# A change to a kernel

A Trainium2 kernel in raw Bass. Each change is traced through the code before it is run; then its result is given, and at the end why.

## The inputs

From the reference program:

~~~python
kernel_name = 'mk_lm_tower_d1_tok_ids1024_r4_bf1a18'
~~~

The reference program's inputs, by name, type and shape:

~~~text
x: int32 [4, 1024]
L0_tok_emb_table: float32 [50257, 256]
L0_attn_norm1_w: float32 [256]
L0_attn_norm1_b: float32 [256]
L0_attn_wq: float32 [256, 256]
L0_attn_bq: float32 [256]
L0_attn_wk: float32 [256, 256]
L0_attn_bk: float32 [256]
L0_attn_wv: float32 [256, 256]
L0_attn_bv: float32 [256]
L0_attn_wg: float32 [256, 256]
L0_attn_bg: float32 [256]
L0_attn_wo: float32 [256, 256]
L0_attn_bo: float32 [256]
L0_attn_gn_w: float32 [256]
L0_attn_gn_b: float32 [256]
L0_attn_norm2_w: float32 [256]
L0_attn_norm2_b: float32 [256]
L0_attn_w_in: float32 [256, 1364]
L0_attn_b_in: float32 [1364]
L0_attn_w_out: float32 [682, 256]
L0_attn_b_out: float32 [256]
L0_ffn_gate_w: float32 [256, 32]
L0_ffn_gate_b: float32 [32]
L0_ffn_w1: float32 [32, 256, 1024]
L0_ffn_b1: float32 [32, 1024]
L0_ffn_w2: float32 [32, 1024, 256]
L0_ffn_b2: float32 [32, 256]
~~~

## The kernel

This version passes the check below. Parts that the changes do not touch are left out, as marked.

~~~python
import concourse.bass as bass
from concourse import mybir
from contextlib import ExitStack
import numpy as np
f32 = mybir.dt.float32
bf16 = mybir.dt.bfloat16
i32 = mybir.dt.int32
u32 = mybir.dt.uint32
ALU = mybir.AluOpType
ACT = mybir.ActivationFunctionType
AX = mybir.AxisListType
P = 128
B, S, D = 4, 1024, 256
T = B * S
KD = D // P
H, HD = 16, 16
J = 4
GT = J * P
G = T // GT
HID = 682
NH = -(-HID // P)
HW = [min(P, HID - n * P) for n in range(NH)]
E, F, C = 32, 1024, 308
MF = F // P
SP_ = 104
SJ = 3
CP = SP_ * SJ
ROW = D + 2
EPS = 1e-5
DUMP = CP
V_N1W, V_N1B, V_BQ, V_BK, V_BG, V_GNW, V_GNB, V_N2W, V_N2B = range(0, 18, 2)
V_BU = 18
V_BGL = V_BU + NH
V_ALL = V_BGL + NH
K_PE = 0
K_Q = K_PE + 8 * D
K_K = K_Q + KD * P
K_BD = K_K + KD * P
K_CAUSAL = K_BD + KD * P
K_ID = K_CAUSAL + P
K_STRICT = K_ID + P
K_IOTA = K_STRICT + P
K_TOK = K_IOTA + E
K_PAR = K_TOK + 8
K_ALL = K_PAR + 2
# ... lines 46 to 58 left out
    same = (p[:, None] // HD == p[None, :] // HD)
# ... lines 60 to 70 left out
def build(nc, idx, emb, consts, empty, vecs, rows, wq, wk, wv, wg, wo, w_in, w_out, gate_w, gate_b, w1, b1, w2, b2,
          out, xe):
    ctx = ExitStack()
    with ctx:
        def sb(name, shape, dt=f32):
            return ctx.enter_context(nc.sbuf_tensor(name, shape, dt))
        def sem(name):
            return ctx.enter_context(nc.semaphore(name))
        const = sb("const", [P, K_ALL])
        vec = sb("vec", [P, V_ALL])
        row = sb("row", [P, 3, D])
        gb = sb("gb", [P, E])
        Wq, Wk, Wv, Wg, Wo = (sb(n, [P, KD, D]) for n in ("Wq", "Wk", "Wv", "Wg", "Wo"))
        Win = sb("Win", [P, KD, 2 * HID])
        Wout = sb("Wout", [P, NH, D])
        Gw = sb("Gw", [P, KD, E])
        strict = sb("strict", [P, P], bf16)
        ones = sb("ones", [P, P], bf16)
        half = sb("half", [P, 64])
        euler = sb("euler", [P, J])
        emptyrow = sb("emptyrow", [SP_, SJ * ROW])
        B1 = sb("B1", [P, E, MF])
        B2 = sb("B2", [P, E, KD])
        pe_tab = const[:, K_PE:K_Q].rearrange("p (c d) -> p c d", d=D)
        q_tab = const[:, K_Q:K_K].rearrange("p (m n) -> p m n", m=KD)
        k_tab = const[:, K_K:K_BD].rearrange("p (m n) -> p m n", m=KD)
        bd_tab = const[:, K_BD:K_CAUSAL]
        causal = const[:, K_CAUSAL:K_ID]
        ident = const[:, K_ID:K_STRICT]
# ... lines 100 to 107 left out
        qT = sb("qT", [P, KD, GT])
        kT = sb("kT", [P, KD, GT])
        kX = sb("kX", [P, 2, KD, GT])
        gateT = sb("gateT", [P, KD, GT])
        v = sb("v", [P, J, D])
        ktok = sb("ktok", [P, J, D])
        sm = sb("sm", [P, J, 4, P])
        state = sb("state", [P, KD * P])
# ... lines 116 to 123 left out
        prodT = sb("prodT", [P, NH, GT])
# ... lines 125 to 140 left out
        def tiny(n):
            off[0] += n
            return small[:, off[0] - n:off[0]]
        st_h, st_2, st_3 = (tiny(24).rearrange("p (j n) -> p j n", j=J) for _ in range(3))
        mv_h, mv_2, mv_3 = (tiny(8).rearrange("p (j n) -> p j n", j=J) for _ in range(3))
        ve_h, r1, va_h, r2, ve_2, r_2, ve_3, r_3, dl, ed, den, wt1 = (tiny(J) for _ in range(12))
        gsum, gvar, grst = (tiny(64) for _ in range(3))
        pos, slf, over = (tiny(J * 2) for _ in range(3))
        W1 = [sb(f"W1{n}", [P, KD, F]) for n in range(2)]
        W2 = [sb(f"W2{n}", [P, MF, D]) for n in range(2)]
        xr = [kX[0:SP_, n, :, :].rearrange("p k n -> p (k n)")[:, 0:SJ * ROW].rearrange("p (j n) -> p j n", j=SJ)
              for n in range(2)]
        xeT = [t[:, :, 0:CP] for t in (qT, kT)]
        heT = prodT[:, :, :].rearrange("p n t -> p (n t)")[:, 0:MF * CP].rearrange("p (m c) -> p m c", m=MF)
        yT = v[:, :, :].rearrange("p j d -> p (j d)")[:, 0:KD * CP].rearrange("p (k c) -> p k c", k=KD)
        yw = ktok[0:SP_, 0:SJ, :]
        bank = [ctx.enter_context(nc.psum_tensor(f"bank{n}", [P, 512], f32)) for n in range(8)]
        in_small, in_w, in_ffn, in_moe, in_empty = (sem(n) for n in ("in_small", "in_w", "in_ffn", "in_moe", "in_empty"))
        consts_set = sem("consts_set")
# ... lines 160 to 168 left out
        v_full, v_taken = sem("v_full"), sem("v_taken")
# ... lines 170 to 189 left out
        oacc_set, slot_set, wt_set = sem("oacc_set"), sem("slot_set"), sem("wt_set")
        scattered = sem("scattered")
        bn = sem("bn")
        w1_in = [sem(f"w1_in{n}") for n in range(2)]
        w2_in = [sem(f"w2_in{n}") for n in range(2)]
        xr_in = [sem(f"xr_in{n}") for n in range(2)]
        xeT_full, xeT_taken = sem("xeT_full"), sem("xeT_taken")
        h1_full, h1_taken = sem("h1_full"), sem("h1_taken")
        y_full, y_taken = sem("y_full"), sem("y_taken")
        yt_full, yt_taken = sem("yt_full"), sem("yt_taken")
        added = sem("added")
        block = ctx.enter_context(nc.Block())
        def wait(eng, s, n):
            if isinstance(n, int) and n <= 0:
                return
            eng.wait_ge(s, n)
        def wait_apart(eng, s, n):
            wait(eng, s, n)
            if not isinstance(n, int):
                eng.sem_inc(passed, 1)
        def steps(eng, step):
            step(0, 0, True, False, True, 0)
            with eng.Fori(0, (G - 2) // 2) as i:
                for r in range(2):
                    step(i * 2 + (1 + r), (1 + r) % 2, True, True, True, i + r)
            step(G - 1, 1, True, True, False, G // 2 - 1)
            step(G, 0, False, True, False, G // 2)
        def experts(eng, part):
            part(0, 0, True, False, 1)
            part(1, 1, False, False, 1)
            with eng.Fori(0, (E - 4) // 2) as i:
                for r in range(2):
                    part(i * 2 + (2 + r), r, False, False, i + 2)
            part(E - 2, 0, False, False, E // 2)
            part(E - 1, 1, False, True, E // 2)
        @block.sync
        def _(sp):
            sp.dma_start(const[:, :], consts).then_inc(in_small, 16)
            sp.dma_start(vec[:, :], vecs).then_inc(in_small, 16)
            sp.dma_start(row[:, :, :], rows.partition_broadcast(P)).then_inc(in_small, 16)
            sp.dma_start(gb[:, :], gate_b.partition_broadcast(P)).then_inc(in_small, 16)
            sp.dma_start(Gw[:, :, :], gate_w.rearrange("(k p) n -> p k n", p=P)).then_inc(in_small, 16)
            for dst, src in ((Wq, wq), (Wk, wk), (Wg, wg), (Wv, wv), (Wo, wo)):
                sp.dma_start(dst[:, :, :], src.rearrange("(k p) n -> p k n", p=P)).then_inc(in_w, 16)
            sp.dma_start(Win[:, :, :], w_in.rearrange("(k p) n -> p k n", p=P)).then_inc(in_ffn, 16)
            full = HID // P
            sp.dma_start(Wout[:, 0:full, :], w_out[0:full * P, :].rearrange("(k p) n -> p k n", p=P)).then_inc(in_ffn, 16)
            sp.dma_start(Wout[0:HID - full * P, full, :], w_out[full * P:HID, :]).then_inc(in_ffn, 16)
            sp.dma_start(emptyrow[:, :], empty.rearrange("p j n -> p (j n)")).then_inc(in_empty, 16)
            sp.wait_ge(in_empty, 16)
            sp.dma_start(xe.rearrange("(e p j) n -> p e (j n)", e=E, p=SP_),
                         emptyrow[:, :].unsqueeze(1).to_broadcast([SP_, E, SJ * ROW])).then_inc(slots_empty, 16)
            sp.dma_start(B1[:, :, :], b1).then_inc(in_moe, 16)
            sp.dma_start(B2[:, :, :], b2).then_inc(in_moe, 16)
            for n in range(2):
                sp.dma_start(W1[n][:, :, :], w1[n]).then_inc(w1_in[n], 16)
                sp.dma_start(W2[n][:, :, :], w2[n]).then_inc(w2_in[n], 16)
            out_g = out[0:T, :].rearrange("(g j p) d -> g p j d", j=J, p=P)
            def step(s, par, first, second, ahead, seq):
                if second:
                    wait(sp, hf_set, 2 * s)
                    sp.dma_start(out_g[s - 1], hf[:, :, :]).then_inc(out_done, 16)
            steps(sp, step)
            sp.dma_start(out[T:T + DUMP, :].rearrange("(p j) d -> p (j d)", p=SP_), emptyrow[:, 0:SJ * D]).then_inc(out_done, 16)
            sp.wait_ge(scattered, 16 * 2 * J * G)
            xe_e = xe.rearrange("(e p j) n -> e p j n", e=E, p=SP_)
            def part(e, b, first, last, n):
                if first:
                    for x in range(2):
                        sp.dma_start(xr[x], xe_e[x]).then_inc(xr_in[x], 16)
                    return
                if last:
                    return
                wait(sp, y_full, 2 * e)
                sp.dma_start(W1[1 - b][:, :, :], w1[e + 1]).then_inc(w1_in[1 - b], 16)
                sp.dma_start(W2[1 - b][:, :, :], w2[e + 1]).then_inc(w2_in[1 - b], 16)
                wait(sp, added, 16 * SJ * e)
                sp.dma_start(xr[1 - b], xe_e[e + 1]).then_inc(xr_in[1 - b], 16)
            experts(sp, part)
            sp.wait_ge(out_done, 16 * (G + 1))
        @block.gpsimd
        def _(pool):
            pool.memset(half[:, :], -0.5).then_inc(consts_set, 1)
            pool.memset(euler[:, :], float(np.e)).then_inc(consts_set, 1)
            pool.memset(ones[:, :], 1.0).then_inc(consts_set, 1)
            pool.memset(oacc[:, :], 0.0).then_inc(consts_set, 1)
            pool.wait_ge(consts_set, 4)
            pool.wait_ge(in_small, 16 * 5)
            def gather(g):
                wait_apart(pool, h_set, g)
                pool.dma_start(idxg[:, :], idx[g]).then_inc(idx_in, 16)
                wait_apart(pool, idx_in, 16 * (g + 1))
                for j in range(J):
                    pool.indirect_dma_start(emb_in[:, j, :], None, emb,
                                            bass.IndirectOffsetOnAxis(ap=idxg[:, j:j + 1], axis=0)).then_inc(emb_landed, 16)
            def head(g, par):
                wait_apart(pool, emb_landed, 16 * J * (g + 1))
                pool.tensor_tensor(hres[par][:, :, :], emb_in[:, :, :], pe_tab[:, J * par:J * par + J, :],
                                   ALU.add).then_inc(h_set, 1)
            def head_roots(g, par):
                wait_apart(pool, stats_h, g + 1)
# ... lines 291 to 301 left out
            def a_plus_bo(g, par):
                wait_apart(pool, an_set, g + 1)
                pool.tensor_tensor(a[par][:, :, :], a[par][:, :, :],
                                   row[:, 1, :].unsqueeze(1).to_broadcast([P, J, D]), ALU.add).then_inc(abo_set, 1)
# ... lines 306 to 309 left out
            def step(s, par, first, second, ahead, seq):
                p = s - 1
                if ahead:
                    gather(s + 1)
                if second:
                    wait_apart(pool, wo_taken, 2 * s)
                    wait_apart(pool, out_done, 16 * p)
                    wait_apart(pool, xt_set, p)
                    pool.tensor_tensor(hf[:, :, :], hres[1 - par][:, :, :], a[1 - par][:, :, :], ALU.add).then_inc(hx_add, 1)
                    wait_apart(pool, hx_add, s)
                    pool.tensor_tensor(hf[:, :, :], hf[:, :, :], row[:, 2, :].unsqueeze(1).to_broadcast([P, J, D]),
                                       ALU.add).then_inc(hx_set, 1)
                if ahead:
                    head(s + 1, 1 - par)
                    head_roots(s + 1, 1 - par)
                if first:
                    for n in range(2):
                        if n == 1 and ahead:
                            a_plus_bo(s + 1, 1 - par)
                        wait_apart(pool, gvar_set, 2 * s + n + 1)
                        gv = gvar[:, 32 * n:32 * n + 32]
                        pool.tensor_scalar(gv, gv, 1.0 / HD, EPS, ALU.mult, ALU.add).then_inc(gve_set, 1)
                        wait_apart(pool, gve_set, 2 * s + n + 1)
                        pool.tensor_tensor(grst[:, 32 * n:32 * n + 32], gv, half[:, 0:32], ALU.pow).then_inc(grst_set, 1)
                if second:
                    wait_apart(pool, stats_3, s)
                    pool.tensor_scalar(ve_3, mv_3[:, :, 1], EPS, None, ALU.add).then_inc(ve_3_set, 1)
                    wait_apart(pool, ve_3_set, s)
                    pool.tensor_tensor(r_3, ve_3, half[:, 0:J], ALU.pow).then_inc(r_3_set, 1)
                    wait_apart(pool, dl_set, s)
                    pool.tensor_tensor(ed, euler[:, :], dl, ALU.pow).then_inc(ed_set, 1)
                if first:
                    wait_apart(pool, stats_2, s + 1)
                    pool.tensor_scalar(ve_2, mv_2[:, :, 1], EPS, None, ALU.add).then_inc(ve_2_set, 1)
                    wait_apart(pool, ve_2_set, s + 1)
                    pool.tensor_tensor(r_2, ve_2, half[:, 0:J], ALU.pow).then_inc(r_2_set, 1)
                if second:
                    if isinstance(s, int) and s == 1:
                        pass
                    pool.wait_ge(slots_empty, 16)
                    wait_apart(pool, slot_set, s)
                    wait_apart(pool, wt_set, s)
                    for j in range(J):
                        for k in range(2):
                            pool.indirect_dma_start(
                                xe, bass.IndirectOffsetOnAxis(ap=slot[:, 2 * j + k:2 * j + k + 1], axis=0),
                                pl[:, j, k, :], None, bounds_check=E * CP - 1, oob_is_err=False).then_inc(scattered, 16)
            steps(pool, step)
            def part(e, b, first, last, n):
                if first:
                    pool.wait_ge(out_done, 16 * (G + 1))
                wait_apart(pool, added, 16 * SJ * e)
                for j in range(SJ):
                    if j == 0:
                        wait_apart(pool, yt_taken, 2 * (e + 1))
                    pool.indirect_dma_start(
                        out, bass.IndirectOffsetOnAxis(ap=xr[b][:, j, D:D + 1].bitcast(i32), axis=0),
                        yw[:, j, :], None, compute_op=ALU.add).then_inc(added, 16)
            experts(pool, part)
            pool.wait_ge(added, 16 * SJ * E)
        @block.scalar
        def _(act):
            act.wait_ge(in_small, 16 * 5)
            def vcol(n):
                return vec[:, n:n + 1]
            def normed(g, par):
                wait(act, a_set, g + 1)
                wait(act, r2_set, g + 1)
                for j in range(J):
                    last = act.activation(an[:, j, :], a[par][:, j, :], ACT.Copy, scale=r2[:, j:j + 1])
                last.then_inc(an_set, 1)
            def xT(g):
                for k in range(KD):
                    wait(act, xT_full, KD * g + k + 1)
                    act.activation(xnT[:, k, :], bank[6 + k][:, :], ACT.Identity,
                                   scale=vcol(V_N1W + k), bias=vcol(V_N1B + k)).then_inc(xT_taken, 1)
            normed(0, 0)
            xT(0)
            def step(s, par, first, second, ahead, seq):
                p = s - 1
                def u(j):
                    if not second:
                        return
                    wait(act, u_full, NH * p + j + 1)
                    wait(act, prod_set, NH * p + max(j - 1, 0))
                    w = HW[j]
                    act.activation(su[0:w, j % 2, :], bank[4][0:w, :], ACT.Silu,
                                   bias=vec[0:w, V_BU + j:V_BU + j + 1]).then_inc(u_taken, 1)
                def take_ret(c):
                    if not first:
                        return
                    wait(act, ret_full, J * s + c + 1)
                    if c == 0:
                        wait(act, gn_set, 2 * s)
                    act.activation(ret[:, c, :], bank[6][:, 0:D], ACT.Copy).then_inc(ret_taken, 1)
                def squares(n):
                    if not first:
                        return
                    wait(act, xc_set, 2 * s + n + 1)
                    wait(act, gvar_set, 2 * s + n)
                    act.activation(sq[:, :, :], ret[:, 2 * n:2 * n + 2, :], ACT.Square).then_inc(sq_set, 1)
# ... lines 411 to 442 left out
                if first:
                    for m in range(KD):
                        wait(act, gnT_full, KD * s + m + 1)
                        act.activation(gnT[:, m, :], bank[m][:, :], ACT.Identity,
                                       scale=vcol(V_GNW + m), bias=vcol(V_GNB + m)).then_inc(gnT_taken, 1)
                if second:
                    for k in range(KD):
                        wait(act, xtT_full, KD * p + k + 1)
                        act.activation(xtT[:, k, :], bank[4 + k][:, :], ACT.Copy).then_inc(xtT_taken, 1)
                if ahead:
                    xT(s + 1)
            steps(act, step)
            act.wait_ge(in_moe, 32)
            def part(e, b, first, last, n):
                def take_x(e, b):
                    for k in range(KD):
                        wait(act, xeT_full, KD * e + k + 1)
                        act.activation(xeT[b][:, k, :], bank[4 + k][:, 0:CP], ACT.Copy).then_inc(xeT_taken, 1)
                if first:
                    take_x(0, 0)
                for m in range(MF):
                    wait(act, h1_full, MF * e + m + 1)
                    if m == 0:
                        wait(act, y_full, KD * e)
                    act.activation(heT[:, m, :], bank[m % 2][:, 0:CP], ACT.Gelu,
                                   bias=B1_e(act, e, m)).then_inc(h1_taken, 1)
                if not last:
                    take_x(e + 1, 1 - b)
            def B1_e(act, e, m):
                return B1[:, :, :].rearrange("p e m -> p (e m)")[:, bass.ds(e * MF + m, 1)]
            experts(act, part)
        @block.vector
        def _(dve):
            dve.wait_ge(in_small, 16 * 5)
            dve.tensor_copy(strict[:, :], const[:, K_STRICT:K_IOTA]).then_inc(strict_set, 1)
            dve.tensor_copy(tokf[:, :], tok0).then_inc(strict_set, 1)
            dve.wait_ge(consts_set, 4)
            def stats(x, st, mv, done, n_bn):
                for j in range(J):
                    last = dve.bn_stats(st[:, j, :], x[:, j, :])
                last.then_inc(bn, 1)
                wait_apart(dve, bn, n_bn)
                for j in range(J):
                    last = dve.bn_aggr(mv[:, j, :], st[:, j, :])
                last.then_inc(done, 1)
            def bn_count(s, first, second, ahead, which):
                n = 1 + (3 * s - 1 if not (isinstance(s, int) and s == 0) else 0)
                if isinstance(s, int) and s == G:
                    n = 1 + 3 * s - 2
                order = [ahead, second, first]
                return n + sum(order[:which + 1])
            def head_stats(g, par, n_bn):
                wait(dve, h_set, g + 1)
                stats(hres[par], st_h, mv_h, stats_h, n_bn)
            def head_norm(g, par):
                wait(dve, r1_set, g + 1)
                wait(dve, hx_add, g - 1)
                for j in range(J):
                    last = dve.tensor_scalar(a[par][:, j, :], hres[par][:, j, :], mv_h[:, j, 0:1], r1[:, j:j + 1],
                                             ALU.subtract, ALU.mult)
                last.then_inc(a_set, 1)
            head_stats(0, 0, 1)
            head_norm(0, 0)
            def step(s, par, first, second, ahead, seq):
                p = s - 1
                def glu(j):
                    if not second:
                        return
                    w = HW[j]
                    wait(dve, g_full, NH * p + j + 1)
                    wait(dve, u_taken, NH * p + j + 1)
                    dve.scalar_tensor_tensor(prodT[0:w, j, :], bank[5][0:w, :], vec[0:w, V_BGL + j:V_BGL + j + 1],
                                             su[0:w, j % 2, :], ALU.add, ALU.mult).then_inc(prod_set, 1)
                def mask(c):
                    if not first:
                        return
                    for q in range(4):
                        wait(dve, sc_full, 16 * s + 4 * c + q + 1)
                        dve.tensor_tensor(sm[:, q, :, :], bank[q][:, :].rearrange("p (h n) -> p h n", h=4),
                                          causal.unsqueeze(1).to_broadcast([P, 4, P]), ALU.mult).then_inc(sc_masked, 1)
                def next_state(c):
                    if not first:
                        return
                    wait(dve, kv_full, J * s + c + 1)
                    if par == 0 and c == 0:
                        dve.tensor_tensor(state[:, :], bank[7][:, 0:D], bd_tab, ALU.mult).then_inc(state_set, 1)
                        return
                    dve.tensor_tensor(stmp[:, :], bank[7][:, 0:D], state[:, :], ALU.add).then_inc(kv_added, 1)
                    dve.wait_ge(kv_added, seq * 7 + (4 * par + c))
                    dve.tensor_tensor(state[:, :], stmp[:, :], bd_tab, ALU.mult).then_inc(state_set, 1)
                def gn_mean(n):
                    if not first:
                        return
                    r4 = ret[:, 2 * n:2 * n + 2, :].rearrange("p j (h d) -> p (j h) d", h=H)
                    gs = gsum[:, 32 * n:32 * n + 32]
                    wait(dve, ret_taken, J * s + 2 * n + 2)
                    dve.tensor_reduce(gs, r4, AX.X, ALU.add).then_inc(gsum_set, 1)
                    wait(dve, gsum_set, 2 * s + n + 1)
                    dve.scalar_tensor_tensor(r4, gs.unsqueeze(2).to_broadcast([P, 32, HD]), -1.0 / HD, r4,
                                             ALU.mult, ALU.add).then_inc(xc_set, 1)
                def gn_var(n):
                    if not first:
                        return
                    wait(dve, sq_set, 2 * s + n + 1)
                    if n == 0:
                        wait(dve, grst_set, 2 * s)
                    dve.tensor_reduce(gvar[:, 32 * n:32 * n + 32],
                                      sq[:, :, :].rearrange("p j (h d) -> p (j h) d", h=H), AX.X, ALU.add).then_inc(gvar_set, 1)
                if first:
                    for n in range(4):
                        w, m = n // 2, n % 2
                        wait(dve, qk_full, 4 * s + n + 1)
                        dve.scalar_tensor_tensor(
# ... lines 556 to 558 left out
                            (q_tab, k_tab)[w][:, m, :].unsqueeze(1).to_broadcast([P, J, P]),
                            ALU.add, ALU.mult).then_inc(qk_taken, 1)
                    for i in range(2):
                        wait(dve, v_full, 2 * s + i + 1)
                        dve.tensor_tensor(v[:, 2 * i:2 * i + 2, :], bank[i][:, :].rearrange("p (j d) -> p j d", j=2),
                                          row[:, 0, :].unsqueeze(1).to_broadcast([P, 2, D]), ALU.add).then_inc(v_taken, 1)
                glu(0)
                mask(0)
                glu(1)
# ... lines 568 to 612 left out
                def residual(i):
                    if not first:
                        return
                    wait(dve, abo_set, s + 1)
                    wait(dve, wo_full, 2 * s + i + 1)
                    dve.tensor_tensor(a[par][:, 2 * i:2 * i + 2, :], bank[2 + i][:, :].rearrange("p (j d) -> p j d", j=2),
                                      a[par][:, 2 * i:2 * i + 2, :], ALU.add).then_inc(wo_taken, 1)
# ... lines 620 to 646 left out
                if second:
# ... lines 648 to 666 left out
                    dve.scalar_tensor_tensor(slf, idf[:, :, :].rearrange("p j k -> p (j k)"), float(CP), pos,
                                             ALU.mult, ALU.add).then_inc(route, 1)
                    dve.tensor_scalar(over, pos, float(C), 1e6, ALU.is_ge, ALU.mult).then_inc(route, 1)
                    dve.wait_ge(route, 7 * p + 7)
                    dve.tensor_tensor(slot[:, :], slf, over, ALU.add).then_inc(slot_set, 1)
                if first:
                    wait(dve, r_2_set, s + 1)
# ... lines 674 to 676 left out
                    last.then_inc(x2n_set, 1)
            steps(dve, step)
            def part(e, b, first, last, n):
                def weighted(e, b):
                    wait(dve, added, 16 * SJ * e)
                    for n in range(2):
                        wait(dve, yt_full, 2 * e + n + 1)
                        for j in ((0, 1), (2,))[n]:
                            ins = dve.tensor_scalar(yw[:, j, :], bank[2 + n][0:SP_, (j % 2) * D:(j % 2 + 1) * D],
                                                    xr[b][:, j, D + 1:D + 2], None, ALU.mult)
                        ins.then_inc(yt_taken, 1)
                if not first:
                    weighted(e - 1, 1 - b)
                for k in range(KD):
                    wait(dve, y_full, KD * e + k + 1)
                    dve.tensor_scalar(yT[:, k, :], bank[6 + k][:, 0:CP],
                                      B2[:, :, :].rearrange("p e k -> p (e k)")[:, bass.ds(e * KD + k, 1)], None,
                                      ALU.add).then_inc(y_taken, 1)
                if last:
                    weighted(e, b)
            dve.wait_ge(in_moe, 32)
            experts(dve, part)
        @block.tensor
        def _(pe):
            pe.wait_ge(in_small, 16 * 5)
            pe.wait_ge(strict_set, 2)
            pe.wait_ge(consts_set, 4)
            def mm(o, l, r, start, stop, loose=False):
                return pe.matmul(o, l, r, start=start, stop=stop, skip_group_check=loose)
            def xT(g):
                wait(pe, an_set, g + 1)
                wait(pe, ret_taken, J * g)
                wait(pe, state_set, J * g)
                for k in range(KD):
                    for j in range(J):
                        last = pe.transpose(bank[6 + k][:, j * P:(j + 1) * P], an[:, j, k * P:(k + 1) * P], ident)
                    last.then_inc(xT_full, 1)
            xT(0)
            pe.wait_ge(in_w, 16 * 5)
            def step(s, par, first, second, ahead, seq):
                p = s - 1
                def glu(j):
                    if not second:
                        return
                    w = HW[j]
                    if j == 0:
                        wait(pe, x2T_taken, KD * s)
                        if first:
                            wait(pe, gate_taken, KD * (s + 1))
                        else:
                            wait(pe, lg_taken, p)
                            wait(pe, cnt_taken, p)
                    wait(pe, u_taken, NH * p + j)
                    for k in range(KD):
                        last = mm(bank[4][0:w, :], Win[:, k, j * P:j * P + w], x2T[:, k, :], k == 0, k == KD - 1)
                    last.then_inc(u_full, 1)
                    wait(pe, prod_set, NH * p + j)
                    for k in range(KD):
                        last = mm(bank[5][0:w, :], Win[:, k, HID + j * P:HID + j * P + w], x2T[:, k, :], k == 0, k == KD - 1)
                    last.then_inc(g_full, 1)
# ... lines 737 to 751 left out
                def chunk(c):
# ... lines 753 to 758 left out
                        for m in range(KD):
                            mm(bank[6][:, m * P:(m + 1) * P], qT[:, m, t], state[:, m * P:(m + 1) * P], m == 0, False, True)
                    for m in range(KD):
                        last = mm(bank[7][:, m * P:(m + 1) * P], ktok[:, c, m * P:(m + 1) * P], v[:, c, m * P:(m + 1) * P],
                                  True, True)
                    last.then_inc(kv_full, 1)
                    for q in range(4):
                        wait(pe, sc_masked, 16 * s + 4 * c + q + 1)
                        for n in range(4):
                            h = (n // 2) * 8 + 2 * q + n % 2
                            last = mm(bank[6][:, h * HD:(h + 1) * HD], sm[:, q, n, :], v[:, c, h * HD:(h + 1) * HD],
                                      empty_state and q == 0 and n == 0, q == 3 and n == 3, True)
                        if q == 3:
                            last.then_inc(ret_full, 1)
# ... lines 773 to 884 left out
            def chunk(c):
                chunk(c).then_inc(ret_full, 1)
            steps(pe, step)
            def part(e, b, first, last, n):
                def to_features(e, b, n):
                    wait(pe, xr_in[b], 16 * n)
                    wait(pe, xeT_taken, KD * e)
                    for k in range(KD):
                        for j in range(SJ):
                            ins = pe.transpose(bank[4 + k][:, j * SP_:(j + 1) * SP_], xr[b][:, j, k * P:(k + 1) * P],
                                               const[0:SP_, K_ID:K_ID + SP_])
                        ins.then_inc(xeT_full, 1)
                def to_tokens(e):
                    wait(pe, y_taken, KD * (e + 1))
                    wait(pe, yt_taken, 2 * e)
                    for n in range(2):
                        for j in ((0, 1), (2,))[n]:
                            for k in range(KD):
                                ins = pe.transpose(bank[2 + n][0:SP_, (j % 2) * D + k * P:(j % 2) * D + (k + 1) * P],
                                                   yT[:, k, j * SP_:(j + 1) * SP_], ident)
                        ins.then_inc(yt_full, 1)
                if first:
                    to_features(0, 0, 1)
                wait(pe, w1_in[b], 16 * n)
                wait(pe, xeT_taken, KD * (e + 1))
                for m in range(MF):
                    wait(pe, h1_taken, MF * e + m - 1)
                    for k in range(KD):
                        ins = mm(bank[m % 2][:, 0:CP], W1[b][:, k, m * P:(m + 1) * P], xeT[b][:, k, :], k == 0, k == KD - 1)
                    ins.then_inc(h1_full, 1)
                if not first:
                    to_tokens(e - 1)
                if not last:
                    to_features(e + 1, 1 - b, n if b == 0 else n + 1)
                wait(pe, w2_in[b], 16 * n)
                wait(pe, h1_taken, MF * (e + 1))
                for k in range(KD):
                    wait(pe, y_taken, KD * e)
                    for m in range(MF):
                        ins = mm(bank[6 + k][:, 0:CP], W2[b][:, m, k * P:(k + 1) * P], heT[:, m, :], m == 0, m == MF - 1)
                    ins.then_inc(y_full, 1)
                if last:
                    to_tokens(e)
            experts(pe, part)
def kernel(**x):
    import concourse.bacc as _bacc
    from concourse.bass_utils import run_bass_kernel_spmd as _run
    def get(name):
        return np.asarray(x[name])
    def columns(a, n):
        a = np.concatenate([a, np.zeros(n * P - a.shape[0], a.dtype)])
        return a.reshape(n, P).T
    A, M = "L0_attn_", "L0_ffn_"
# ... lines 938 to 956 left out
    args = [nc.dram_tensor(n, v.shape, mybir.dt.from_np(v.dtype), kind="ExternalInput").ap() for n, v in arrays.items()]
    out = nc.dram_tensor("out", [T + DUMP, D], f32, kind="ExternalOutput").ap()
    xe = nc.dram_tensor("xe", [E * CP, ROW], f32, kind="Internal").ap()
# ... lines 960 to 963 left out
~~~

## The check

Each version is built for the chip and then run in the instruction-level simulator with its race detector on. The run must end, and the outputs must be finite and agree with the reference within bounds. A version can fail by a data race, a semaphore race, a deadlock, NaN or inf, wrong values, a read of memory that it has not written, or a refusal by the build. The simulator fills memory that was never written with NaN and refuses most reads of bytes that still belong to an earlier tile.

## Change 1, to the kernel above

~~~diff
--- before.py
+++ after.py
@@ -3,6 +3,7 @@
 from contextlib import ExitStack
 import numpy as np
 f32 = mybir.dt.float32
+f32r = mybir.dt.float32r
 bf16 = mybir.dt.bfloat16
 i32 = mybir.dt.int32
 u32 = mybir.dt.uint32
@@ -72,14 +73,20 @@
           out, xe):
     ctx = ExitStack()
     with ctx:
+        place = [ctx]
         def sb(name, shape, dt=f32):
-            return ctx.enter_context(nc.sbuf_tensor(name, shape, dt))
+            return place[-1].enter_context(nc.sbuf_tensor(name, shape, dt))
         def sem(name):
             return ctx.enter_context(nc.semaphore(name))
         const = sb("const", [P, K_ALL])
         vec = sb("vec", [P, V_ALL])
         row = sb("row", [P, 3, D])
         gb = sb("gb", [P, E])
+        B1 = sb("B1", [P, E, MF])
+        B2 = sb("B2", [P, E, KD])
+        W1 = sb("W1", [P, KD, F])
+        W2 = sb("W2", [P, MF, D])
+        place.append(ExitStack())
         Wq, Wk, Wv, Wg, Wo = (sb(n, [P, KD, D]) for n in ("Wq", "Wk", "Wv", "Wg", "Wo"))
         Win = sb("Win", [P, KD, 2 * HID])
         Wout = sb("Wout", [P, NH, D])
@@ -89,8 +96,6 @@
         half = sb("half", [P, 64])
         euler = sb("euler", [P, J])
         emptyrow = sb("emptyrow", [SP_, SJ * ROW])
-        B1 = sb("B1", [P, E, MF])
-        B2 = sb("B2", [P, E, KD])
         pe_tab = const[:, K_PE:K_Q].rearrange("p (c d) -> p c d", d=D)
         q_tab = const[:, K_Q:K_K].rearrange("p (m n) -> p m n", m=KD)
         k_tab = const[:, K_K:K_BD].rearrange("p (m n) -> p m n", m=KD)
@@ -109,7 +114,7 @@
         kT = sb("kT", [P, KD, GT])
         kX = sb("kX", [P, 2, KD, GT])
         gateT = sb("gateT", [P, KD, GT])
-        v = sb("v", [P, J, D])
+        vz = sb("vz", [P, J, H * 4 * HD])
         ktok = sb("ktok", [P, J, D])
         sm = sb("sm", [P, J, 4, P])
         state = sb("state", [P, KD * P])
@@ -146,14 +151,17 @@
         ve_h, r1, va_h, r2, ve_2, r_2, ve_3, r_3, dl, ed, den, wt1 = (tiny(J) for _ in range(12))
         gsum, gvar, grst = (tiny(64) for _ in range(3))
         pos, slf, over = (tiny(J * 2) for _ in range(3))
-        W1 = [sb(f"W1{n}", [P, KD, F]) for n in range(2)]
-        W2 = [sb(f"W2{n}", [P, MF, D]) for n in range(2)]
-        xr = [kX[0:SP_, n, :, :].rearrange("p k n -> p (k n)")[:, 0:SJ * ROW].rearrange("p (j n) -> p j n", j=SJ)
-              for n in range(2)]
-        xeT = [t[:, :, 0:CP] for t in (qT, kT)]
-        heT = prodT[:, :, :].rearrange("p n t -> p (n t)")[:, 0:MF * CP].rearrange("p (m c) -> p m c", m=MF)
-        yT = v[:, :, :].rearrange("p j d -> p (j d)")[:, 0:KD * CP].rearrange("p (k c) -> p k c", k=KD)
-        yw = ktok[0:SP_, 0:SJ, :]
+        place.pop().close()
+        place.append(ctx.enter_context(ExitStack()))
+        W1h, W1l = (sb(n, [P, KD, F], f32r) for n in ("W1h", "W1l"))
+        W2h, W2l = (sb(n, [P, MF, D], f32r) for n in ("W2h", "W2l"))
+        xr = [sb(f"xr{n}", [SP_, SJ, ROW]) for n in range(2)]
+        meta = [sb(f"meta{n}", [SP_, SJ, 2]) for n in range(2)]
+        xeh, xel = (sb(n, [P, KD, CP], f32r) for n in ("xeh", "xel"))
+        he = sb("he", [P, 2, CP])
+        heh, hel = (sb(n, [P, MF, CP], f32r) for n in ("heh", "hel"))
+        yT = sb("yT", [P, KD, CP])
+        yw = sb("yw", [SP_, SJ, D])
         bank = [ctx.enter_context(nc.psum_tensor(f"bank{n}", [P, 512], f32)) for n in range(8)]
         in_small, in_w, in_ffn, in_moe, in_empty = (sem(n) for n in ("in_small", "in_w", "in_ffn", "in_moe", "in_empty"))
         consts_set = sem("consts_set")
@@ -190,10 +198,13 @@
         oacc_set, slot_set, wt_set = sem("oacc_set"), sem("slot_set"), sem("wt_set")
         scattered = sem("scattered")
         bn = sem("bn")
-        w1_in = [sem(f"w1_in{n}") for n in range(2)]
-        w2_in = [sem(f"w2_in{n}") for n in range(2)]
+        w1_in, w2_in = sem("w1_in"), sem("w2_in")
+        w1h_set, w1l_set = sem("w1h_set"), sem("w1l_set")
+        w2h_set, w2l_set = sem("w2h_set"), sem("w2l_set")
+        meta_set = sem("meta_set")
+        heh_set, hel_set = sem("heh_set"), sem("hel_set")
         xr_in = [sem(f"xr_in{n}") for n in range(2)]
-        xeT_full, xeT_taken = sem("xeT_full"), sem("xeT_taken")
+        xeT_full, xeh_set, xel_set = sem("xeT_full"), sem("xeh_set"), sem("xel_set")
         h1_full, h1_taken = sem("h1_full"), sem("h1_taken")
         y_full, y_taken = sem("y_full"), sem("y_taken")
         yt_full, yt_taken = sem("yt_full"), sem("yt_taken")
@@ -207,6 +218,9 @@
             wait(eng, s, n)
             if not isinstance(n, int):
                 eng.sem_inc(passed, 1)
+        def own_columns(j, g, n):
+            whole = vz[:, j, g * 256:g * 256 + 16]
+            return bass.AP(whole.tensor, whole.offset, [list(whole.ap[0]), [256, n], [4 * HD + HD, 4], [1, HD]])
         def steps(eng, step):
             step(0, 0, True, False, True, 0)
             with eng.Fori(0, (G - 2) // 2) as i:
@@ -241,9 +255,8 @@
                          emptyrow[:, :].unsqueeze(1).to_broadcast([SP_, E, SJ * ROW])).then_inc(slots_empty, 16)
             sp.dma_start(B1[:, :, :], b1).then_inc(in_moe, 16)
             sp.dma_start(B2[:, :, :], b2).then_inc(in_moe, 16)
-            for n in range(2):
-                sp.dma_start(W1[n][:, :, :], w1[n]).then_inc(w1_in[n], 16)
-                sp.dma_start(W2[n][:, :, :], w2[n]).then_inc(w2_in[n], 16)
+            sp.dma_start(W1[:, :, :], w1[0]).then_inc(w1_in, 16)
+            sp.dma_start(W2[:, :, :], w2[0]).then_inc(w2_in, 16)
             out_g = out[0:T, :].rearrange("(g j p) d -> g p j d", j=J, p=P)
             def step(s, par, first, second, ahead, seq):
                 if second:
@@ -255,16 +268,17 @@
             xe_e = xe.rearrange("(e p j) n -> e p j n", e=E, p=SP_)
             def part(e, b, first, last, n):
                 if first:
-                    for x in range(2):
-                        sp.dma_start(xr[x], xe_e[x]).then_inc(xr_in[x], 16)
-                    return
+                    sp.dma_start(xr[0][:, :, :], xe_e[0]).then_inc(xr_in[0], 16)
                 if last:
                     return
-                wait(sp, y_full, 2 * e)
-                sp.dma_start(W1[1 - b][:, :, :], w1[e + 1]).then_inc(w1_in[1 - b], 16)
-                sp.dma_start(W2[1 - b][:, :, :], w2[e + 1]).then_inc(w2_in[1 - b], 16)
-                wait(sp, added, 16 * SJ * e)
-                sp.dma_start(xr[1 - b], xe_e[e + 1]).then_inc(xr_in[1 - b], 16)
+                if not first:
+                    wait(sp, xeT_full, KD * e)
+                    wait(sp, meta_set, e)
+                sp.dma_start(xr[1 - b][:, :, :], xe_e[e + 1]).then_inc(xr_in[1 - b], 16)
+                wait(sp, w1l_set, KD * (e + 1))
+                sp.dma_start(W1[:, :, :], w1[e + 1]).then_inc(w1_in, 16)
+                wait(sp, w2l_set, KD * (e + 1))
+                sp.dma_start(W2[:, :, :], w2[e + 1]).then_inc(w2_in, 16)
             experts(sp, part)
             sp.wait_ge(out_done, 16 * (G + 1))
         @block.gpsimd
@@ -273,7 +287,8 @@
             pool.memset(euler[:, :], float(np.e)).then_inc(consts_set, 1)
             pool.memset(ones[:, :], 1.0).then_inc(consts_set, 1)
             pool.memset(oacc[:, :], 0.0).then_inc(consts_set, 1)
-            pool.wait_ge(consts_set, 4)
+            pool.memset(vz[:, :, :], 0.0).then_inc(consts_set, 1)
+            pool.wait_ge(consts_set, 5)
             pool.wait_ge(in_small, 16 * 5)
             def gather(g):
                 wait_apart(pool, h_set, g)
@@ -358,12 +373,14 @@
             def part(e, b, first, last, n):
                 if first:
                     pool.wait_ge(out_done, 16 * (G + 1))
+                wait_apart(pool, xr_in[b], 16 * n)
                 wait_apart(pool, added, 16 * SJ * e)
+                pool.tensor_copy(meta[b][:, :, :], xr[b][:, :, D:ROW]).then_inc(meta_set, 1)
+                wait_apart(pool, meta_set, e + 1)
+                wait_apart(pool, yt_taken, SJ * (e + 1))
                 for j in range(SJ):
-                    if j == 0:
-                        wait_apart(pool, yt_taken, 2 * (e + 1))
                     pool.indirect_dma_start(
-                        out, bass.IndirectOffsetOnAxis(ap=xr[b][:, j, D:D + 1].bitcast(i32), axis=0),
+                        out, bass.IndirectOffsetOnAxis(ap=meta[b][:, j, 0:1].bitcast(i32), axis=0),
                         yw[:, j, :], None, compute_op=ALU.add).then_inc(added, 16)
             experts(pool, part)
             pool.wait_ge(added, 16 * SJ * E)
@@ -454,21 +471,45 @@
             steps(act, step)
             act.wait_ge(in_moe, 32)
             def part(e, b, first, last, n):
-                def take_x(e, b):
+                def xe_high(e):
                     for k in range(KD):
                         wait(act, xeT_full, KD * e + k + 1)
-                        act.activation(xeT[b][:, k, :], bank[4 + k][:, 0:CP], ACT.Copy).then_inc(xeT_taken, 1)
-                if first:
-                    take_x(0, 0)
+                        act.activation(xeh[:, k, :], bank[4 + k][:, 0:CP], ACT.Copy).then_inc(xeh_set, 1)
+                def w1_high(e):
+                    wait(act, w1_in, 16 * (e + 1))
+                    wait(act, h1_full, MF * e)
+                    for k in range(KD):
+                        act.activation(W1h[:, k, :], W1[:, k, :], ACT.Copy).then_inc(w1h_set, 1)
+                def w2_high(e, k):
+                    if k == 0:
+                        wait(act, w2_in, 16 * (e + 1))
+                        wait(act, y_full, KD * e)
+                    act.activation(W2h[:, 4 * k:4 * k + 4, :], W2[:, 4 * k:4 * k + 4, :], ACT.Copy).then_inc(w2h_set, 1)
+                def weighted(e, b):
+                    wait(act, added, 16 * SJ * e)
+                    wait(act, meta_set, e + 1)
+                    for j in range(SJ):
+                        wait(act, yt_full, SJ * e + j + 1)
+                        act.activation(yw[:, j, :], bank[4 + j // 2][0:SP_, (j % 2) * D:(j % 2 + 1) * D], ACT.Copy,
+                                       scale=meta[b][:, j, 1:2]).then_inc(yt_taken, 1)
+                if first:
+                    xe_high(0)
+                    w1_high(0)
                 for m in range(MF):
                     wait(act, h1_full, MF * e + m + 1)
-                    if m == 0:
-                        wait(act, y_full, KD * e)
-                    act.activation(heT[:, m, :], bank[m % 2][:, 0:CP], ACT.Gelu,
-                                   bias=B1_e(act, e, m)).then_inc(h1_taken, 1)
+                    wait(act, hel_set, MF * e + m - 1 if m > 1 or not first else 0)
+                    act.activation(he[:, m % 2, :], bank[m % 4][:, 0:CP], ACT.Gelu,
+                                   bias=B1_col(e, m)).then_inc(h1_taken, 1)
+                    if m == 1 or m == 3:
+                        w2_high(e, m // 2)
+                    if m == 5 and not first:
+                        weighted(e - 1, 1 - b)
                 if not last:
-                    take_x(e + 1, 1 - b)
-            def B1_e(act, e, m):
+                    xe_high(e + 1)
+                    w1_high(e + 1)
+                else:
+                    weighted(e, b)
+            def B1_col(e, m):
                 return B1[:, :, :].rearrange("p e m -> p (e m)")[:, bass.ds(e * MF + m, 1)]
             experts(act, part)
         @block.vector
@@ -476,7 +517,7 @@
             dve.wait_ge(in_small, 16 * 5)
             dve.tensor_copy(strict[:, :], const[:, K_STRICT:K_IOTA]).then_inc(strict_set, 1)
             dve.tensor_copy(tokf[:, :], tok0).then_inc(strict_set, 1)
-            dve.wait_ge(consts_set, 4)
+            dve.wait_ge(consts_set, 5)
             def stats(x, st, mv, done, n_bn):
                 for j in range(J):
                     last = dve.bn_stats(st[:, j, :], x[:, j, :])
@@ -560,8 +601,11 @@
                             ALU.add, ALU.mult).then_inc(qk_taken, 1)
                     for i in range(2):
                         wait(dve, v_full, 2 * s + i + 1)
-                        dve.tensor_tensor(v[:, 2 * i:2 * i + 2, :], bank[i][:, :].rearrange("p (j d) -> p j d", j=2),
-                                          row[:, 0, :].unsqueeze(1).to_broadcast([P, 2, D]), ALU.add).then_inc(v_taken, 1)
+                        for jj in range(2):
+                            last = dve.tensor_tensor(own_columns(2 * i + jj, 0, 4),
+                                                     bank[i][:, jj * D:(jj + 1) * D].rearrange("p (g r d) -> p g r d", g=4, r=4),
+                                                     row[:, 0, :].rearrange("p (g r d) -> p g r d", g=4, r=4), ALU.add)
+                        last.then_inc(v_taken, 1)
                 glu(0)
                 mask(0)
                 glu(1)
@@ -677,30 +721,47 @@
                     last.then_inc(x2n_set, 1)
             steps(dve, step)
             def part(e, b, first, last, n):
-                def weighted(e, b):
-                    wait(dve, added, 16 * SJ * e)
-                    for n in range(2):
-                        wait(dve, yt_full, 2 * e + n + 1)
-                        for j in ((0, 1), (2,))[n]:
-                            ins = dve.tensor_scalar(yw[:, j, :], bank[2 + n][0:SP_, (j % 2) * D:(j % 2 + 1) * D],
-                                                    xr[b][:, j, D + 1:D + 2], None, ALU.mult)
-                        ins.then_inc(yt_taken, 1)
-                if not first:
-                    weighted(e - 1, 1 - b)
+                def xe_low(e):
+                    for k in range(KD):
+                        wait(dve, xeh_set, KD * e + k + 1)
+                        dve.tensor_tensor(xel[:, k, :], bank[4 + k][:, 0:CP], xeh[:, k, :].bitcast(f32),
+                                          ALU.subtract).then_inc(xel_set, 1)
+                def w1_low(e):
+                    for k in range(KD):
+                        wait(dve, w1h_set, KD * e + k + 1)
+                        dve.tensor_tensor(W1l[:, k, :], W1[:, k, :], W1h[:, k, :].bitcast(f32),
+                                          ALU.subtract).then_inc(w1l_set, 1)
+                def w2_low(e, k):
+                    wait(dve, w2h_set, KD * e + k + 1)
+                    t = slice(4 * k, 4 * k + 4)
+                    dve.tensor_tensor(W2l[:, t, :], W2[:, t, :], W2h[:, t, :].bitcast(f32), ALU.subtract).then_inc(w2l_set, 1)
+                if first:
+                    xe_low(0)
+                    w1_low(0)
+                for m in range(MF):
+                    wait(dve, h1_taken, MF * e + m + 1)
+                    dve.tensor_copy(heh[:, m, :], he[:, m % 2, :]).then_inc(heh_set, 1)
+                    wait(dve, heh_set, MF * e + m + 1)
+                    dve.tensor_tensor(hel[:, m, :], he[:, m % 2, :], heh[:, m, :].bitcast(f32), ALU.subtract).then_inc(hel_set, 1)
+                    if m == 2 or m == 4:
+                        w2_low(e, m // 2 - 1)
+                if not last:
+                    xe_low(e + 1)
+                    w1_low(e + 1)
                 for k in range(KD):
                     wait(dve, y_full, KD * e + k + 1)
+                    if k == 0:
+                        wait(dve, yt_full, SJ * e)
                     dve.tensor_scalar(yT[:, k, :], bank[6 + k][:, 0:CP],
                                       B2[:, :, :].rearrange("p e k -> p (e k)")[:, bass.ds(e * KD + k, 1)], None,
                                       ALU.add).then_inc(y_taken, 1)
-                if last:
-                    weighted(e, b)
             dve.wait_ge(in_moe, 32)
             experts(dve, part)
         @block.tensor
         def _(pe):
             pe.wait_ge(in_small, 16 * 5)
             pe.wait_ge(strict_set, 2)
-            pe.wait_ge(consts_set, 4)
+            pe.wait_ge(consts_set, 5)
             def mm(o, l, r, start, stop, loose=False):
                 return pe.matmul(o, l, r, start=start, stop=stop, skip_group_check=loose)
             def xT(g):
@@ -759,14 +820,14 @@
                         for m in range(KD):
                             mm(bank[6][:, m * P:(m + 1) * P], qT[:, m, t], state[:, m * P:(m + 1) * P], m == 0, False, True)
                     for m in range(KD):
-                        last = mm(bank[7][:, m * P:(m + 1) * P], ktok[:, c, m * P:(m + 1) * P], v[:, c, m * P:(m + 1) * P],
+                        last = mm(bank[7][:, m * P:(m + 1) * P], ktok[:, c, m * P:(m + 1) * P], own_columns(c, 2 * m, 2),
                                   True, True)
                     last.then_inc(kv_full, 1)
                     for q in range(4):
                         wait(pe, sc_masked, 16 * s + 4 * c + q + 1)
                         for n in range(4):
                             h = (n // 2) * 8 + 2 * q + n % 2
-                            last = mm(bank[6][:, h * HD:(h + 1) * HD], sm[:, q, n, :], v[:, c, h * HD:(h + 1) * HD],
+                            last = mm(bank[6][:, h // 4 * 64:h // 4 * 64 + 64], sm[:, q, n, :], vz[:, c, h * 64:h * 64 + 64],
                                       empty_state and q == 0 and n == 0, q == 3 and n == 3, True)
                         if q == 3:
                             last.then_inc(ret_full, 1)
@@ -888,7 +949,7 @@
             def part(e, b, first, last, n):
                 def to_features(e, b, n):
                     wait(pe, xr_in[b], 16 * n)
-                    wait(pe, xeT_taken, KD * e)
+                    wait(pe, yt_taken, SJ * (e - 1) if not first or e else 0)
                     for k in range(KD):
                         for j in range(SJ):
                             ins = pe.transpose(bank[4 + k][:, j * SP_:(j + 1) * SP_], xr[b][:, j, k * P:(k + 1) * P],
@@ -896,33 +957,41 @@
                         ins.then_inc(xeT_full, 1)
                 def to_tokens(e):
                     wait(pe, y_taken, KD * (e + 1))
-                    wait(pe, yt_taken, 2 * e)
-                    for n in range(2):
-                        for j in ((0, 1), (2,))[n]:
-                            for k in range(KD):
-                                ins = pe.transpose(bank[2 + n][0:SP_, (j % 2) * D + k * P:(j % 2) * D + (k + 1) * P],
-                                                   yT[:, k, j * SP_:(j + 1) * SP_], ident)
+                    wait(pe, xel_set, KD * (e + 2) if not last or not same(e) else KD * E)
+                    for j in range(SJ):
+                        for k in range(KD):
+                            ins = pe.transpose(bank[4 + j // 2][0:SP_, (j % 2) * D + k * P:(j % 2) * D + (k + 1) * P],
+                                               yT[:, k, j * SP_:(j + 1) * SP_], ident)
                         ins.then_inc(yt_full, 1)
+                def same(x):
+                    return isinstance(x, int) and x == E - 1
+                def product(o, high, low, n, steps):
+                    for k in range(steps):
+                        n(k)
+                        (ah, bh), (al, bl) = high(k), low(k)
+                        for t, (x, y) in enumerate(((ah, bh), (ah, bl), (al, bh))):
+                            ins = mm(o, x, y, k == 0 and t == 0, k == steps - 1 and t == 2)
+                    return ins
                 if first:
                     to_features(0, 0, 1)
-                wait(pe, w1_in[b], 16 * n)
-                wait(pe, xeT_taken, KD * (e + 1))
+                wait(pe, w1l_set, KD * (e + 1))
+                wait(pe, xel_set, KD * (e + 1))
                 for m in range(MF):
-                    wait(pe, h1_taken, MF * e + m - 1)
-                    for k in range(KD):
-                        ins = mm(bank[m % 2][:, 0:CP], W1[b][:, k, m * P:(m + 1) * P], xeT[b][:, k, :], k == 0, k == KD - 1)
-                    ins.then_inc(h1_full, 1)
-                if not first:
-                    to_tokens(e - 1)
+                    wait(pe, h1_taken, MF * e + m - 3 if m > 3 or not first else 0)
+                    t = slice(m * P, (m + 1) * P)
+                    product(bank[m % 4][:, 0:CP], lambda k: (W1h[:, k, t], xeh[:, k, :]),
+                            lambda k: (W1l[:, k, t], xel[:, k, :]), lambda k: None, KD).then_inc(h1_full, 1)
+                    if m == 3 and not first:
+                        to_tokens(e - 1)
                 if not last:
                     to_features(e + 1, 1 - b, n if b == 0 else n + 1)
-                wait(pe, w2_in[b], 16 * n)
-                wait(pe, h1_taken, MF * (e + 1))
+                wait(pe, w2l_set, KD * (e + 1))
                 for k in range(KD):
+                    t = slice(k * P, (k + 1) * P)
                     wait(pe, y_taken, KD * e)
-                    for m in range(MF):
-                        ins = mm(bank[6 + k][:, 0:CP], W2[b][:, m, k * P:(k + 1) * P], heT[:, m, :], m == 0, m == MF - 1)
-                    ins.then_inc(y_full, 1)
+                    product(bank[6 + k][:, 0:CP], lambda m: (W2h[:, m, t], heh[:, m, :]),
+                            lambda m: (W2l[:, m, t], hel[:, m, :]),
+                            lambda m: wait(pe, hel_set, MF * e + m + 1) if k == 0 else None, MF).then_inc(y_full, 1)
                 if last:
                     to_tokens(e)
             experts(pe, part)
~~~

### Trace

1. The diff, in order.
- `f32r` is added. `sb` allocates from `place[-1]`.
- B1, B2 and single W1, W2 move to the permanent area; a nested stack holds Wq through the step buffers.
- `v` becomes `vz` [P, 4, 1024].
- `place.pop().close()` frees the step buffers. W1h/W1l, W2h/W2l, xr, meta, xeh/xel, he, heh/hel, yT, yw are allocated after it.
- Semaphores: single w1_in/w2_in; new w1h/w1l, w2h/w2l, meta, heh/hel, xeh/xel sets.
- `own_columns` is added for vz.
- SP reorders the expert loads.
- Pool clears vz (consts_set 5) and copies meta.
- ACT makes the high parts xeh, W1h and W2h and takes over `weighted`; DVE makes heh and the low parts.
- PE: vz operands, three-term products, `to_tokens` in banks 4 and 5 with one yt_full per j.

2. vz. `own_columns(j, g, n)` starts at g*256 with steps 256, 80, 1. Head h=4g+r lands at h*64+r*16, inside its own 64-column block, since 4*HD+HD=80. Chunk's matmul for head h writes columns h//4*64 to +64: zeros everywhere except the head's 16 columns. Only the first matmul has start, and adding zeros to neighbours is harmless. Memset precedes use: DVE and PE both wait for consts_set 5, and exactly five memsets increment it. The [2,4,16] moving operand is 128 elements, matching 128 output columns. Values hold.

3. Expert counters, e=0. SP loads xr[0], then xr[1], then waits w1l_set 2 before reloading W1. ACT: xeT_full 1 and 2, then W1h after w1_in 16. DVE: xel, W1l. PE needs w1l_set 2 and xel_set 2, then runs m=0..3 freely on banks 0..3, and m=4 needs h1_taken 1. ACT at m=2 needs hel_set 1. DVE supplies it. w2_high at m=1 and 3, w2_low at m=2 and 4. PE's y product needs w2l_set 2. All are reachable.

4. e=1 and e=2. At e=1 SP waits xeT_full 2 and meta_set 1, then overwrites xr[0] with expert 2; PE's transposes and the Pool's copy have both read it. `to_features(2, 0, n+1)` waits xr_in[0] 32, which is the second load. `to_features(2)` waits yt_taken 3: ACT's `weighted(0)` at m=5 of part 1. PE's m=5 needs h1_taken 8+2, so there is no cycle. For e=2, i=0, n=2: correct. For e=30 and 31, n=16: correct. No deadlock shows.

5. Reuse of he, heh, xeh, W1h. he[m%2] is rewritten after hel_set 8e+m-1, which covers m-2. `w1_high(e+1)` waits h1_full 8(e+1), so PE has finished with W1h, and PE's own w1l wait covers DVE's read. heh of expert e+1 is written after h1_taken of that expert; PE reached that h1 after issuing expert e's y product, whose matmuls complete in program order. These close.

6. Do the new tensors overlay first-phase bytes still in use? Offsets from the start of the closed area: Wq..Wo 10240, Win 10912, Wout 6144, Gw 8192, ending at 35488; strict 256, ones 256, half 256, euler 16; emptyrow from 36272 to 39368 (padding would shift this slightly). New: four weights of 8192 take 0 to 32768; xr0 32768 to 35864; xr1 35864 to 38960. So xr1 overlies emptyrow.

7. Who still reads emptyrow? SP issues `out[T:T + DUMP, :] ... emptyrow[:, 0:SJ * D]` with out_done. Next comes `sp.wait_ge(scattered, ...)`, which does not count that DMA. In part 0 SP then issues the load of xr[1] immediately. The only waits for out_done 16*(G+1) are the Pool's in its part and SP's at the very end; neither precedes this load. On the DMA engines, the Trainium skill says two DMAs on one queue are not ordered across the 16 engines and the completion semaphore is the ordering available. A WAR between the dump's read and xr1's write therefore has no edge. Real time leaves a long gap, since step G's routing and scatters intervene, and a detector may grant same-queue order to reads. In the old code xr lay over kX, so this overlap is new.

8. The last hf store also lacks a wait by ACT and DVE before they write the new tensors, but hf's place is in left-out lines, so no verdict rests on it.

9. PSUM banks in `to_tokens`/`weighted`. The new PE loop over j puts j=0 and j=1 both in bank 4 and increments yt_full after each j. The old code incremented once per bank. ACT does `wait(act, yt_full, SJ * e + j + 1)` and reads `bank[4 + j // 2][0:SP_, ...]`. Can ACT read bank 4 for j=0 while PE writes j=1?

10. Middle trips: `weighted(e-1)` comes after ACT's wait h1_full 8e+6. PE issues m=5 after `to_tokens(e-1)` at m=3, so all six transposes are complete before ACT reads. Ordered there.

11. Last trip, e=31: PE ends with `to_tokens(31)`; ACT's else branch runs `weighted(31, 1)` after its m loop. Its guards are added 16*3*31, meta_set 32, yt_full 94. Value 94 arrives when j=0 is transposed. PE goes straight on to j=1, columns 256 to 511 of bank 4, partitions 0 to 103, with no wait on yt_taken between. ACT reads columns 0 to 255 of bank 4, the same partitions. Nothing orders the two. If ACT is already waiting at yt_full, the overlap is direct: meta(31) and the adds of expert 30 may or may not be done earlier, but no edge makes them later than PE. The PSUM page states that TensorE writing and ScalarE reading the same bank and quadrant at once is a collision even at disjoint columns.

12. Remaining: f32r tensors are written by ACT and DVE with f32r outputs and read by PE as pairs; DVE subtractions have at most one PSUM input; the Pool touches only SBUF. Three-term products keep precision near fp32. The banks' last step readers are partly left out.

13. Weighing: arithmetic and counters hold. Two accesses lack order: the load of xr[1] over emptyrow, met first at expert 0, and the bank 4 read beside PE's j=1 transposes at expert 31, which is unordered on every schedule. Both are data races, so a race report is the forecast; the doubt is whether the detector orders same-queue DMAs and whether it judges banks rather than bytes.

Verdict before the run: it fails with a data race (chance of passing: 23 in 100).

### Result

The version failed with a data race.

~~~text
PsumBankConflict: PSUM bank conflict (core 0): Activation READ(bank4) and the earlier PE WRITE(bank4) both use PSUM bank 4, partitions 0-31, and nothing orders them: the earlier instruction is PE instruction #5702 and engine Activation is only synchronized with PE instructions through #5700.
Prior Instruction I-5390 :  PE Matmult out=[dt.float32@bank4_set+384:[[512, 104], [1, 128]]] in=[dt.float32@const_set+2944:[[3242, 128], [1, 128]], dt.float32@yT_set+416:[[624, 128], [1, 104]]] start_tensor_calc=True stop_tensor_calc=True is_transpose=True tile_size=(128, 128) tile_position=(0, 0)  update:S[yt_full]++1
Current Instruction I-1527 : ACT Activation wait:S[yt_full]>=94 out=[dt.float32@yw_set:[[768, 104], [1, 256]]] in=[dt.float32@bank4_set:[[512, 104], [1, 256]], 0, dt.float32@meta1_set+1:[[6, 104], [1, 1]], 0] func=ActivationFunctionType.Copy  update:S[yt_taken]++1
~~~

## Trying a fix

Step 11 found it: the message is ACT's read of bank4 after yt_full>=94 in weighted(31, 1), beside PE's j=1 transpose at offset 384. The repair must make ACT wait for the last write of each bank: 95 for j=0 and j=1, 96 for j=2.

~~~diff
--- before.py
+++ after.py
@@ -490,5 +490,5 @@
                     wait(act, meta_set, e + 1)
                     for j in range(SJ):
-                        wait(act, yt_full, SJ * e + j + 1)
+                        wait(act, yt_full, SJ * e + min(j | 1, SJ - 1) + 1)
                         act.activation(yw[:, j, :], bank[4 + j // 2][0:SP_, (j % 2) * D:(j % 2 + 1) * D], ACT.Copy,
                                        scale=meta[b][:, j, 1:2]).then_inc(yt_taken, 1)
~~~

The wait counts are now 2, 2 and 3 past SJ * e, so both halves of bank 4 are written before ACT reads either, and bank 5 is complete before j=2. PE's transposes need no yt_taken from the same expert, so no cycle arises; yt_taken still rises by three. The run had reached expert 31, which leaves mainly the final scatters and the comparison of values. The load over emptyrow in step 7 was not reported by then and remains a smaller risk. Chance of passing: 87 in 100.

The patched version passed the check.

The run confirms that `min(j | 1, SJ - 1)` cures the fault; the patched version was not run on a chip. Given up on the last trip is the overlap of ACT's j=0 read with PE's j=1 transposes. The forecast says that the repair "must" make ACT wait for the last write of each bank; that is one repair, and on the last trip alone PE could instead wait for ACT's j=0 read before it transposes j=1 into bank 4. The forecast says "The load over emptyrow in step 7" remains a smaller risk; no such load exists, since `Gw` is `[P, KD, E]`, 256 bytes per partition, so emptyrow ends at 31432, below xr1 at 35864.

## Why change 1 failed

The deciding rule comes from the message and the Trainium skill's PSUM page: a TensorE write and a ScalarE read are kept apart by bank and quadrant, disjoint columns included. The page measures an error and mostly wrong reads, so a chip run would be harmed whenever the two overlap (not run). Before the change, one `yt_full` increment per bank protected the DVE reader.

The trace in hindsight. The forecast was right, by the right cause: step 11 found it, and steps 9 and 10 hold.

Step 6 is false. `Gw` is `[P, KD, E]` with E = 32, so it takes 2*32*4 = 256 bytes per partition, not 8192. Wq to Gw then end at 27552, and emptyrow lies from 28336 to 31432, padding aside. That is inside W2l (24576 to 32768); xr1, at 35864 to 38960, does not overlie it.

Steps 7 and 13 are therefore false about the load of xr[1] over emptyrow, and no conflict over xr[1] was reported. The overlap to ask about is DVE's write of W2l at expert 0, for which no wait on the dump's `out_done` is printed. That write does come after the load of xr[0], which SP issues after the dump; within one ring a later write follows an earlier read. The patched version makes the same write, and the check reported nothing there; whether a chip is harmed stays open (not run).

Step 8 rested on left-out lines. The doubt whether the detector judges banks rather than bytes is settled: banks.

To carry over. When a semaphore increment moves from once per PSUM bank to once per tile, check that each read is still ordered, before or after, against every TensorE write to the same bank and quadrant, above all on the last trip, where the other waits of the loop may be absent.
